# A change to a kernel

A Trainium2 kernel in Tile. Each change is traced through the code before it is run; then its result is given, and at the end why.

## The inputs

From the reference program:

~~~python
kernel_name = 'mk_seq_preln_d4_jaxref_r8_3be235'
~~~

The reference program's inputs, by name, type and shape:

~~~text
L0_attn_x: float32 [2, 1024, 128]
L0_attn_ln_g: float32 [128]
L0_attn_ln_b: float32 [128]
L0_attn_W_in: float32 [128, 512]
L0_attn_conv_w: float32 [256, 4]
L0_attn_conv_b: float32 [256]
L0_attn_W_xp: float32 [256, 40]
L0_attn_W_dt: float32 [8, 256]
L0_attn_b_dt: float32 [256]
L0_attn_A_log: float32 [256, 16]
L0_attn_D_param: float32 [256]
L0_attn_W_out: float32 [256, 128]
L0_attn_res_scale: float32 [1]
L0_ffn_wg: float32 [32, 128]
L0_ffn_w1: float32 [32, 128, 128]
L0_ffn_w2: float32 [32, 128, 128]
L0_ffn_w3: float32 [32, 128, 128]
L0_ffn_sw1: float32 [128, 128]
L0_ffn_sw2: float32 [128, 128]
L0_ffn_sw3: float32 [128, 128]
L1_attn_wq: float32 [128, 128]
L1_attn_w_down: float32 [128, 64]
L1_attn_wk_up: float32 [64, 128]
L1_attn_wv_up: float32 [64, 128]
L1_attn_wo: float32 [128, 128]
L1_ffn_router_w: float32 [128, 8]
L1_ffn_router_b: float32 [8]
L1_ffn_w1: float32 [8, 128, 512]
L1_ffn_b1: float32 [8, 512]
L1_ffn_w2: float32 [8, 512, 128]
L1_ffn_b2: float32 [8, 128]
L1_ffn_ow1: float32 [128, 512]
L1_ffn_ob1: float32 [512]
L1_ffn_ow2: float32 [512, 128]
L1_ffn_ob2: float32 [128]
L2_attn_Wq: float32 [128, 128]
L2_attn_Wk: float32 [128, 128]
L2_attn_Wv: float32 [128, 128]
L2_attn_Wo: float32 [128, 128]
L2_ffn_weight: float32 [128, 128]
L2_ffn_alpha: float32 [1]
L2_ffn_bias: float32 [128]
L3_attn_qkv_w: float32 [128, 384]
L3_attn_qkv_b: float32 [384]
L3_attn_qn_scale: float32 [8]
L3_attn_qn_bias: float32 [8]
L3_attn_kn_scale: float32 [8]
L3_attn_kn_bias: float32 [8]
L3_attn_ttt_gate: float32 [128, 512]
L3_attn_ttt_val: float32 [128, 512]
L3_attn_ttt_proj: float32 [512, 128]
L3_attn_proj_w: float32 [128, 128]
L3_attn_proj_b: float32 [128]
L3_ffn_router_w: float32 [7, 128]
L3_ffn_w_gate: float32 [7, 128, 512]
L3_ffn_w_up: float32 [7, 128, 512]
L3_ffn_w_down: float32 [7, 512, 128]
L3_ffn_sw_gate: float32 [1, 128, 512]
L3_ffn_sw_up: float32 [1, 128, 512]
L3_ffn_sw_down: float32 [1, 512, 128]
~~~

## The kernel

This version passes the check below. Parts that the changes do not touch are left out, as marked.

~~~python
from contextlib import ExitStack
import numpy as np
import concourse.bass as bass
import concourse.tile as tile
from concourse import mybir
from concourse.ap import dram_disjoint_views
F32 = mybir.dt.float32
BF16 = mybir.dt.bfloat16
I32 = mybir.dt.int32
AF = mybir.ActivationFunctionType
ALU = mybir.AluOpType
AX = mybir.AxisListType
# ... lines 13 to 15 left out
N = 2048
NT = N // P
D = 128
# ... lines 19 to 42 left out
def _constants():
    r = np.arange(P)
    parts = {}
    parts["ident"] = np.eye(P)
    parts["upper"] = (r[:, None] < r[None, :]).astype(np.float32)
    c = np.arange(192)
    for name, q, k in (("bandq", r[:, None], c[None, :] - 64), ("bandk", c[None, :], r[:, None])):
        parts[name] = np.where((k <= q) & (k >= q - 63), 0.0, NEG)
    page = np.arange(4)
    for name in ("rowq", "rowk"):
        parts[name] = np.zeros((P, P))
    parts["rowk"][0:3] = 1.0
    parts["rowq"][3:7] = (r[:, None] // 32 == page).T
    parts["rowk"][3:7] = np.where(r[:, None] // 32 > page, NEG, 0.0).T
    inv = 1.0 / 10000.0 ** (np.arange(0, 8, 2, dtype=np.float32) / 8)
    ang = np.outer(np.arange(L, dtype=np.float32), inv).astype(np.float32)
    parts["cos"] = np.tile(np.repeat(np.cos(ang).T, 2, 0), (16, 1))
    parts["sin"] = np.tile(np.repeat(np.sin(ang).T, 2, 0) * np.tile([-1.0, 1.0], 4)[:, None], (16, 1))
    parts["slot0"] = np.broadcast_to(np.arange(32) * 320 + 1, (P, 32))
    parts["slot1"] = np.broadcast_to(np.arange(8) * 160 + 1, (P, 8))
    parts["own"] = r[:, None] + 1 + P * np.arange(80)
    parts["tok"] = r[:, None] + P * np.arange(NT)
    parts["thr"] = np.broadcast_to(P * np.arange(NT), (P, NT))
    parts["plane"] = np.broadcast_to(N * np.arange(4) - 16 * N, (P, 4))
    parts["tile"] = np.broadcast_to(np.arange(38), (P, 38))
    return np.ascontiguousarray(
        np.concatenate([parts[n].astype(np.float32) for n, _ in _CONST_COLS], 1)
# ... lines 70 to 88 left out
class Route:
    E, CAP, K, HB = 32, 320, 4, NT // 2
    W = D + 2 * K + 1
    def __init__(self, net, pool, keep, h):
        self.net, self.nc, self.pool, self.h = net, net.nc, pool, h
        self.xf = keep.tile([P, self.HB, self.W], F32, tag="xf", name="xf")
        self.xfT = keep.tile([P, self.HB * P], F32, tag="xfT", name="xfT")
        self.idx = keep.tile([P, self.HB, self.K], I32, tag="idx", name="idx")
# ... lines 97 to 106 left out
        self.nc.gpsimd.tensor_copy(self.xf[:, :, self.W - 1 : self.W], net.tok[:, s].unsqueeze(2))
# ... lines 108 to 126 left out
    def apply(self, x):
# ... lines 128 to 132 left out
        for i in range(self.HB):
            src, out = self.half(x)[:, i, :], self.xf[:, i, 0:D]
# ... lines 135 to 138 left out
    def turn(self, t, g):
        for j in range(4):
            self.net.tr(t[:, j * P : (j + 1) * P], self.xf[:, 4 * g + j, 0:D])
        self.net.evac(self.xfT[:, g * CH : (g + 1) * CH], t)
    def logits(self, t):
        nc, E, HB = self.nc, self.E, self.HB
        lg = t[:, 0 : HB * E].rearrange("p (n e) -> p n e", n=HB)
        for i in range(HB):
            self.net.mm(lg[:, i, :], self.xfT[:, i * P : (i + 1) * P], self.wgT)
        sco, mx = self.sco, self.mx = self.tile("sco", E), self.tile("mx")
        nc.vector.tensor_reduce(mx, lg, AX.X, ALU.max)
        nc.vector.tensor_tensor(sco, lg, mx.unsqueeze(2).to_broadcast([P, HB, E]), ALU.subtract)
    def scores(self):
        self.nc.scalar.activation(self.sco, self.sco, AF.Exp)
    def choose(self):
        nc, net, E, HB = self.nc, self.net, self.E, self.HB
        sco, mx, full = self.sco, self.mx, [P, HB, E]
        nc.vector.tensor_reduce(mx, sco, AX.X, ALU.add)
        nc.vector.reciprocal(mx, mx)
        nc.vector.tensor_tensor(sco, sco, mx.unsqueeze(2).to_broadcast(full), ALU.mult)
        gm, ke, mk = self.tile("gm", 8), self.tile("ke", E), self.tile("mk", E)
        nc.vector.tensor_reduce(gm, sco.rearrange("p n (g e) -> p n g e", g=8), AX.X, ALU.max)
        kg, _ = net.topk_mask(gm, 4, 8, self.seg8, self.pool, "g")
        nc.vector.tensor_copy(
            ke.rearrange("p n (g e) -> p n g e", g=8), kg.unsqueeze(3).to_broadcast([P, HB, 8, 4])
        )
        nc.vector.tensor_tensor(mk, sco, ke, ALU.mult)
        nc.vector.scalar_tensor_tensor(mk, ke, -1.0, mk, ALU.add, ALU.add)
        self.sel, _ = net.topk_mask(mk, self.K, E, self.seg32, self.pool, "e")
    def count(self, t):
        n = self.HB * self.E
        sf = self.sel.rearrange("p n e -> p (n e)")
        self.net.mm(t[:, 0:n], self.net.upper, sf)
        self.net.mm(t[:, n:], self.net.ones, sf)
        c = self.pool.tile([P, 2, self.HB, self.E], F32, tag="cnt", name="cnt")
        self.nc.scalar.copy(c.rearrange("p k n e -> p (k n e)"), t)
        self.inc, self.tot = c[:, 0], c[:, 1]
    def place(self):
        nc, net, E, HB, K, CAP, xf, sco, sel = (
            self.nc, self.net, self.E, self.HB, self.K, self.CAP, self.xf, self.sco, self.sel,
        )
        full, four = [P, HB, E], [P, HB, K, E]
        pos, kp, v8 = self.tile("pos", E), self.tile("mk", E), self.tile("v8", 8)
        if self.h:
            nc.vector.tensor_copy(pos[:, 0, :], self.carry)
        else:
            nc.vector.memset(pos[:, 0, :], 0.0)
        for i in range(1, HB):
            nc.vector.tensor_tensor(pos[:, i, :], pos[:, i - 1, :], self.tot[:, i - 1, :], ALU.add)
        if self.h == 0:
            nc.vector.tensor_tensor(self.carry, pos[:, HB - 1, :], self.tot[:, HB - 1, :], ALU.add)
        nc.vector.tensor_tensor(pos, pos, self.inc, ALU.add)
        nc.vector.scalar_tensor_tensor(kp, pos, float(CAP), sel, ALU.is_lt, ALU.mult)
        nc.vector.tensor_tensor(pos, pos, net.slot0.unsqueeze(1).to_broadcast(full), ALU.add)
        nc.vector.tensor_tensor(pos, pos, kp, ALU.mult)
        for i in range(HB):
            nc.vector.max(v8[:, i, :], pos[:, i, :])
        v = xf[:, :, D : D + K]
        nc.vector.tensor_copy(v, v8[:, :, 0:K])
        f = self.tile("slf", K)
        nc.vector.tensor_scalar(f, v, 0.0, float(E * CAP + 1), ALU.is_equal, ALU.mult)
        nc.vector.scalar_tensor_tensor(f, v, -1.0, f, ALU.add, ALU.add)
        nc.vector.tensor_copy(self.idx, f)
        wt, ws, hit = self.tile("ke", E), self.tile("ws"), self.tile("hit", K, E)
        nc.vector.tensor_tensor(wt, sco, sel, ALU.mult)
        nc.vector.tensor_reduce(ws, wt, AX.X, ALU.add)
        nc.vector.tensor_scalar_add(ws, ws, 1e-9)
        nc.vector.reciprocal(ws, ws)
        nc.vector.tensor_tensor(wt, wt, ws.unsqueeze(2).to_broadcast(full), ALU.mult)
        nc.vector.tensor_tensor(hit, pos.unsqueeze(2).to_broadcast(four), v.unsqueeze(3).to_broadcast(four), ALU.is_equal)
# ... lines 209 to 214 stand in the diff
                    out=ins[(self.h * self.HB + i) * self.K + k],
                    out_offset=bass.IndirectOffsetOnAxis(ap=self.idx[:, i, k : k + 1], axis=0),
                    in_=self.xf[:, i, :],
                    in_offset=None,
                    bounds_check=self.E * self.CAP - 1,
                    oob_is_err=False,
                )
class Net:
    def __init__(self, ctx, tc, a, out):
        self.ctx, self.tc, self.nc, self.a, self.out = ctx, tc, tc.nc, a, out
        self.turn = 0
    def pool(self, ctx, name, bufs=1, **kw):
        return ctx.enter_context(self.tc.tile_pool(name=name, bufs=bufs, **kw))
    def psum(self, ctx, name, bufs=1):
        return self.pool(ctx, name, bufs, space=PSUM)
    def evac(self, out, in_):
        self.turn ^= 1
        if self.turn:
            self.nc.vector.tensor_copy(out, in_)
        else:
            self.nc.scalar.copy(out, in_)
    def mm(self, out, lhsT, rhs, start=True, stop=True):
        self.nc.tensor.matmul(out, lhsT, rhs, start=start, stop=stop)
    def tr(self, out, in_):
        n = in_.shape[0]
        self.nc.tensor.transpose(out, in_, self.ident[:n, :n])
    def row(self, pool, src, width, tag):
        t = pool.tile([P, width], F32, tag=tag, name=tag)
        self.nc.sync.dma_start(t, src.partition_broadcast(P))
        return t
    def ln_tiles(self, pool, tag):
        return (
            pool.tile([P, NT, 6], F32, tag=tag + "st", name=tag + "st"),
            pool.tile([P, NT, 2], F32, tag=tag + "mv", name=tag + "mv"),
            pool.tile([P, 2, NT], F32, tag=tag + "rs", name=tag + "rs"),
        )
    def ln_group(self, x, out, tiles, g):
        self.ln_stats(x, tiles, g)
        self.ln_apply(x, out, tiles, g)
    def ln_stats(self, x, tiles, g):
        nc = self.nc
        st, mv, rstd = tiles
        s = slice(4 * g, 4 * g + 4)
        for i in range(4 * g, 4 * g + 4):
            nc.vector.bn_stats(st[:, i, :], x[:, i, :])
            nc.vector.bn_aggr(mv[:, i, :], st[:, i, :])
        r = rstd[:, 0, s]
        nc.vector.tensor_scalar_add(r, mv[:, s, 1], EPS)
        nc.scalar.activation(r, r, AF.Sqrt)
    def ln_apply(self, x, out, tiles, g):
        nc = self.nc
        st, mv, rstd = tiles
        s = slice(4 * g, 4 * g + 4)
        r, m = rstd[:, 0, s], rstd[:, 1, s]
        nc.vector.reciprocal(r, r)
        nc.vector.scalar_tensor_tensor(m, mv[:, s, 0], -1.0, r, ALU.mult, ALU.mult)
        for i in range(4 * g, 4 * g + 4):
            if i % 2:
                nc.vector.tensor_scalar(
                    out[:, i, :], x[:, i, :], mv[:, i, 0:1], rstd[:, 0, i : i + 1],
                    ALU.subtract, ALU.mult,
                )
            else:
                nc.scalar.activation(
# ... lines 279 to 302 left out
        NT = vals.shape[1]
# ... lines 304 to 354 left out
        for g in range(4):
            nc.sync.dma_start(self.x[:, 4 * g : 4 * g + 4, :], xv[:, 4 * g : 4 * g + 4, :])
        tab = self.tab = c.tile([P, TAB], F32, tag="tab", name="tab")
        at = 0
        for n, w in _CONST_COLS[:-2]:
            setattr(self, n, tab[:, at : at + w])
            at += w
        self.eye = c.tile([P, P], BF16, tag="eye", name="eye")
        self.ones = c.tile([P, P], F32, tag="ones", name="ones")
        nc.gpsimd.memset(self.ones, 1.0)
        self.zeros = c.tile([P, 2, D], F32, tag="zeros", name="zeros")
        nc.gpsimd.memset(self.zeros, 0.0)
        self.nought = c.tile([48, 256], BF16, tag="nought", name="nought")
        nc.gpsimd.memset(self.nought, 0.0)
        self.wbig = self.pool(self.ctx, "wbig")
        self.dram = self.pool(self.ctx, "dram", space=DRAM)
        self.none = self.dram.tile([3, 4 * L], BF16, name="none", tag="none")
    def tables(self):
        self.nc.sync.dma_start(self.tab, self.a["consts"][:, 0:TAB])
        self.nc.vector.tensor_copy(self.eye, self.ident)
    def rows(self):
        self.xe0 = self.dram.tile([32 * 320, 137], F32, name="xe0", tag="xe0")
        self.oe0 = self.dram.tile([4 * N + 1, D], F32, name="oe0", tag="oe0")
        self.xe1 = self.dram.tile([8 * 160, D], F32, name="xe1", tag="xe1")
        self.oe1 = self.dram.tile([8 * 160 + 1, D], F32, name="oe1", tag="oe1")
        self.xe3 = self.dram.tile([38 * P, 133], F32, name="xe3", tag="xe3")
        self.oe3 = self.dram.tile([2 * N + 1, D], F32, name="oe3", tag="oe3")
    def zero_rows(self, zero, t, parts):
        nc = self.nc
        n, w = t.shape
        m = n // P // max(parts, 1)
        v = t[0 : n // P * P, :].rearrange("(p m) d -> p m d", p=P)
        for k in range(parts):
            nc.sync.dma_start(v[:, k * m : (k + 1) * m, :], zero[:, 0:w].unsqueeze(1).to_broadcast([P, m, w]))
        if n % P:
            nc.sync.dma_start(t[n - 1 : n, :], zero[0:1, 0:w])
    def big(self):
        return self.wbig.tile([P, 12288], F32, tag="wbig", name="wbig")
    def load_mamba(self, ctx):
        nc, a = self.nc, self.a
        keep = self.pool(ctx, "m_keep", side="right")
        first = ExitStack()
        early = self.pool(first, "m_early", side="right")
        ln = early.tile([P, 2], F32, tag="ln", name="ln")
        for n, name in enumerate(("ln_g", "ln_b")):
            nc.sync.dma_start(ln[:, n : n + 1], a["L0_attn_" + name].unsqueeze(1))
        self.tables()
        w_in = early.tile([P, 512], F32, tag="w_in", name="w_in")
        nc.sync.dma_start(w_in, a["L0_attn_W_in"])
        conv = early.tile([P, 4], F32, tag="conv", name="conv")
        nc.sync.dma_start(conv, a["L0_attn_conv_w"][P : 2 * P])
        vecs = keep.tile([P, 3, 2], F32, tag="vecs", name="vecs")
        nc.sync.dma_start(vecs[:, 0, :], a["L0_attn_conv_b"].rearrange("(h p) -> p h", p=P))
        taps = early.tile([P, P, 4], F32, tag="taps", name="taps")
        nc.sync.dma_start(taps, a["L0_attn_conv_w"][0:P].partition_broadcast(P))
        w_xp = early.tile([P, 2, 40], F32, tag="w_xp", name="w_xp")
        nc.sync.dma_start(w_xp, a["L0_attn_W_xp"].rearrange("(h p) r -> p h r", p=P))
        w_dt = early.tile([8, 256], F32, tag="w_dt", name="w_dt")
        nc.sync.dma_start(w_dt, a["L0_attn_W_dt"])
        for n, name in ((1, "b_dt"), (2, "D_param")):
            nc.sync.dma_start(vecs[:, n, :], a["L0_attn_" + name].rearrange("(h p) -> p h", p=P))
        am = keep.tile([P, 2, 16], F32, tag="am", name="am")
        nc.sync.dma_start(am, a["L0_attn_A_log"].rearrange("(h p) n -> p h n", p=P))
        w_out = keep.tile([P, 2, D], F32, tag="w_out", name="w_out")
        nc.sync.dma_start(w_out, a["L0_attn_W_out"].rearrange("(h p) d -> p h d", p=P))
# ... lines 420 to 426 stand in the diff
        G = L // CH
        w_u = early.tile([P, 4, P], F32, tag="w_u", name="w_u")
        nc.gpsimd.tensor_tensor(
            w_u, taps.rearrange("p e k -> p k e"), w_in[:, 0:P].unsqueeze(1).to_broadcast([P, 4, P]), ALU.mult
        )
        w_cb = early.tile([P, 2, 48], F32, tag="w_cb", name="w_cb")
        nc.gpsimd.memset(w_cb, 0.0)
        nc.gpsimd.tensor_copy(w_cb[:, :, 0:NS], w_xp[:, :, 24:40])
        nc.gpsimd.tensor_copy(w_cb[:, :, 32:48], w_xp[:, :, 8:24])
        nc.gpsimd.tensor_copy(zero[:, 0:1], w_u[:, 0, 0:1])
        nc.gpsimd.memset(zero, 0.0)
        self.zero_rows(zero, self.xe0, 4)
        u2 = keep.tile([P, 2, N], F32, tag="u2", name="u2")
        zs = keep.tile([P, 2, N], F32, tag="zs", name="zs")
        dt = keep.tile([P, 2, N], F32, tag="dt", name="dt")
        dtuT = keep.tile([P, NT, 256], F32, tag="dtuT", name="dtuT")
        bT = keep.tile([P, NT, NS], F32, tag="bT", name="bT")
        lw = keep.tile([P, 2, L], F32, tag="lw", name="lw")
        cd = self.dram.tile([NS, N], F32, name="cd", tag="cd")
        with first as ctx2:
            pa = self.pool(ctx2, "m_a", side="right")
            ps = self.psum(ctx2, "m_ps", bufs=4)
            ps2 = self.psum(ctx2, "m_ps2", bufs=2)
            h2 = pa.tile([P, NT, D], F32, tag="h2", name="h2")
            xnT = pa.tile([P, B, L + 3], F32, tag="xnT", name="xnT")
            up = pa.tile([P, B, L + 3], F32, tag="up", name="up")
            w8 = pa.tile([8, 256], F32, tag="w8", name="w8")
            w_f = pa.tile([P, 2, 256], F32, tag="w_f", name="w_f")
            nc.gpsimd.memset(xnT[:, :, 0:3], 0.0)
            nc.gpsimd.memset(up[:, :, 0:3], 0.0)
            both = [(b, hf) for b in range(B) for hf in range(2)]
            def cols(b, g):
                return slice(b * L + g * CH, b * L + (g + 1) * CH)
            st = pa.tile([P, NT, 6], F32, tag="st", name="st")
            mv = pa.tile([P, NT, 2], F32, tag="mv", name="mv")
            sca = pa.tile([P, 4, NT], F32, tag="sca", name="sca")
            cv = pa.tile([P, B, L], F32, tag="cv", name="cv")
            def moments(g):
                s = slice(4 * g, 4 * g + 4)
                for i in range(4 * g, 4 * g + 4):
                    nc.vector.bn_stats(st[:, i, :], x[:, i, :])
                    nc.vector.bn_aggr(mv[:, i, :], st[:, i, :])
                m, v = mv[:, s, 0], mv[:, s, 1]
                r, r2, mr, mr2 = (sca[:, k, s] for k in range(4))
                nc.vector.tensor_scalar_add(r, v, EPS)
                nc.scalar.activation(r, r, AF.Sqrt)
                nc.vector.reciprocal(r, r)
                nc.vector.tensor_tensor(r2, v, r, ALU.mult)
                nc.vector.tensor_tensor(r2, r2, r, ALU.mult)
                nc.vector.tensor_scalar_add(r2, r2, EPS)
                nc.scalar.activation(r2, r2, AF.Sqrt)
                nc.vector.reciprocal(r2, r2)
                nc.vector.scalar_tensor_tensor(mr, m, -1.0, r, ALU.mult, ALU.mult)
                nc.vector.tensor_tensor(mr2, mr, r2, ALU.mult)
                nc.vector.tensor_tensor(r2, r, r2, ALU.mult)
                nc.vector.tensor_scalar_add(r, r, 1.0)
            def apply(g):
                for i in range(4 * g, 4 * g + 4):
                    if i % 2:
                        nc.vector.tensor_scalar(
                            h2[:, i, :], x[:, i, :], sca[:, 1, i : i + 1], sca[:, 3, i : i + 1], ALU.mult, ALU.add
                        )
                    else:
                        nc.scalar.activation(
                            h2[:, i, :], x[:, i, :], AF.Identity,
# ... lines 492 to 602 left out
        with ExitStack() as ctx2:
# ... lines 604 to 644 left out
                if n == 0:
                    ys[hf] = ps_y.tile([P, L], F32, tag=f"y{hf}", name=f"y{hf}")
                hc = carried.pop(u)
                for g in range(G):
                    s = slice(g * CH, (g + 1) * CH)
                    self.mm(ys[hf][:, s], self.ident, hc[:, s], start=n == 0, stop=n == NS - 1)
            def close(b, hf):
                tok = slice(b * L, (b + 1) * L)
                yt = sc.tile([P, L], F32, tag="h", name="yt")
                nc.vector.scalar_tensor_tensor(
                    yt, u2[:, hf, tok], vecs[:, 2, hf : hf + 1], ys[hf], ALU.mult, ALU.add
                )
                nc.vector.tensor_tensor(zs[:, hf, tok], zs[:, hf, tok], yt, ALU.mult)
            def project(b, g):
                o = ps_b.tile([P, 4, D], F32, tag="b", name="o")
                for i in range(4):
                    for hf in range(2):
                        at = b * L + (4 * g + i) * P
                        self.mm(
                            o[:, i, :], zs[:, hf, at : at + P], w_out[:, hf, :],
                            start=hf == 0, stop=hf == 1,
                        )
                s = slice(b * TPB + 4 * g, b * TPB + 4 * g + 4)
                nc.vector.scalar_tensor_tensor(x[:, s, :], o, res, x[:, s, :], ALU.mult, ALU.add)
            def turn(hf):
                t = ps_b.tile([P, TPB, P], F32, tag="b", name="dtuT")
                for i in range(TPB):
                    self.tr(t[:, i, :], lw[:, hf, i * P : (i + 1) * P])
                self.evac(dtuT[:, TPB:NT, hf * P : (hf + 1) * P], t)
            def ring():
                return ps_b.tile([P, L], F32, tag="b", name="ring")
            def gate():
                t = ring()
                self.tr(t[:, 0:32], route.wg)
                nc.scalar.copy(route.wgT, t[:, 0:32])
            after = {4: [lambda: turn(0)], 8: [lambda: turn(1)], 34: [lambda: project(0, 0)], 35: [lambda: project(0, 1)]}
            if route:
                after.update({
                    32: [gate],
                    36: [lambda: route.stats(x, 0)],
                    37: [lambda: route.stats(x, 1)],
                    39: [route.roots],
                    40: [lambda: route.apply(x)],
                    42: [lambda: route.turn(ring()[:, 0:CH], 0)],
                    43: [lambda: route.turn(ring()[:, 0:CH], 1)],
                    45: [lambda: route.logits(ring()[:, 0:CH])],
                    46: [route.scores],
                    47: [route.choose],
                    53: [lambda: route.count(ring()[:, 0:CH])],
                    54: [route.place],
                })
            last = {u: (b, hf) for u, (b, n, hf) in enumerate(units) if n == NS - 1}
            eng = mybir.EngineType
            with tc.manual_schedule(engines={eng.PE, eng.Activation, eng.Pool}):
                for k in range(2):
                    scale(k, 0)
                    scale(k, 1)
                    make(k)
                for u in range(len(units)):
                    carry(u)
                    if u - 2 in last:
                        close(*last[u - 2])
                    if u + 2 < len(units):
                        make(u + 2)
                    if u:
# ... lines 710 to 715 stand in the diff
                    project(1, g)
    def moe0_first(self):
        room = self.big()
        safe = 2 * 4096 + 1024
        r = Route(self, Room(room[:, 0:5120]), Room(room[:, safe:]), 0)
        r.room, r.wg = room, r.pool.tile([32, D], F32, tag="wg", name="wg")
        return r
    def moe0(self, first, ins, begin_next=None):
        nc, tc, a, x = self.nc, self.tc, self.a, self.x
        E, CAP, K = 32, 320, 4
        W = D + 2 * K + 1
        room = first.room
        wts = room.rearrange("p (k e h) -> p k e h", k=3, e=E)
        w1, w3, w2 = wts[:, 0], wts[:, 1], wts[:, 2]
        with ExitStack() as ctx:
            po = self.pool(ctx, "e_one")
            wk = self.pool(ctx, "e_k", bufs=2)
            ps = self.psum(ctx, "e_ps", bufs=2)
            sw = po.tile([P, 3, P], F32, tag="sw", name="sw")
            for k, name in enumerate(("sw1", "sw3", "sw2")):
                nc.sync.dma_start(sw[:, k, :], a["L0_ffn_" + name])
            second = Route(self, po, po, 1)
            second.wgT, second.carry = first.wgT, first.carry
            zero = po.tile([P, W], F32, tag="zero", name="zero")
            nc.gpsimd.memset(zero, 0.0)
            def load(parts):
                for s, k in parts:
                    name = ("w1", "w3", "w2")[k]
                    nc.sync.dma_start(
                        wts[:, k, s : s + 8, :], a["L0_ffn_" + name][s : s + 8].rearrange("e d h -> d e h")
                    )
            outs = dram_disjoint_views(self.oe0, E * CAP // P)
            def shared(g):
                xfT = (first, second)[g // 2].xfT
                s = slice(g % 2 * CH, (g % 2 + 1) * CH)
                p1 = ps.tile([P, CH], F32, tag="p1", name="p1")
                p3 = ps.tile([P, CH], F32, tag="p3", name="p3")
                self.mm(p1, sw[:, 0, :], xfT[:, s])
                self.mm(p3, sw[:, 1, :], xfT[:, s])
                hs = wk.tile([P, CH], F32, tag="hs", name="hs")
                nc.scalar.activation(hs, p1, AF.Silu)
                nc.vector.tensor_tensor(hs, hs, p3, ALU.mult)
                o = ps.tile([P, 4, D], F32, tag="o", name="o")
                for j in range(4):
                    self.mm(o[:, j, :], hs[:, j * P : (j + 1) * P], sw[:, 2, :])
                s = slice(4 * g, 4 * g + 4)
                nc.vector.tensor_tensor(x[:, s, :], x[:, s, :], o, ALU.add)
            pairs = {}
            def take(q):
                xe = wk.tile([P, 5, W], F32, tag="xe", name="xe", bufs=4)
                nc.sync.dma_start(xe, self.xe0[q * 640 : (q + 1) * 640, :].rearrange("(n p) d -> p n d", p=P))
                xeT = wk.tile([P, 640], F32, tag="xeT", name="xeT")
                ta = ps.tile([P, CH], F32, tag="o", name="ta")
                tb = ps.tile([P, CH], F32, tag="o2", name="tb")[:, 0:P]
                for j in range(4):
                    self.tr(ta[:, j * P : (j + 1) * P], xe[:, j, 0:D])
                self.tr(tb, xe[:, 4, 0:D])
                nc.scalar.copy(xeT[:, 0:512], ta)
                nc.vector.tensor_copy(xeT[:, 512:640], tb)
                hit = wk.tile([P, 5, K], F32, tag="hit", name="hit")
                tmp = wk.tile([P, 5, K], F32, tag="tmp", name="tmp")
                w = self.last_w = wk.tile([P, 5], F32, tag="w", name="w", bufs=5)
                row = wk.tile([P, 5], F32, tag="row", name="row")
                dst = wk.tile([P, 5], I32, tag="dst", name="dst", bufs=5)
                own = self.own[:, 5 * q : 5 * q + 5]
                nc.vector.tensor_tensor(
                    hit, xe[:, :, D : D + K], own.unsqueeze(2).to_broadcast([P, 5, K]), ALU.is_equal
                )
                nc.vector.tensor_tensor(tmp, hit, xe[:, :, D + K : D + 2 * K], ALU.mult)
                nc.vector.tensor_reduce(w, tmp, AX.X, ALU.add)
                nc.vector.tensor_tensor(tmp, hit, self.plane.unsqueeze(1).to_broadcast([P, 5, K]), ALU.mult)
                nc.vector.tensor_reduce(row, tmp, AX.X, ALU.add)
                nc.vector.scalar_tensor_tensor(row, row, float(16 * N), xe[:, :, W - 1], ALU.add, ALU.add)
                nc.vector.tensor_scalar(dst, row, float(4 * N), None, ALU.min)
                pairs[q] = [xeT, w, dst]
            def into(q):
                xeT = pairs[q][0]
                hT = wk.tile([P, 640], F32, tag="hT", name="hT")
                for m in range(2):
                    e = 2 * q + m
                    s = slice(m * CAP, (m + 1) * CAP)
                    p1 = ps.tile([P, CH], F32, tag="p1", name="p1")
                    p3 = ps.tile([P, CH], F32, tag="p3", name="p3")
                    self.mm(p1[:, :CAP], w1[:, e, :], xeT[:, s])
                    self.mm(p3[:, :CAP], w3[:, e, :], xeT[:, s])
                    nc.scalar.activation(hT[:, s], p1[:, :CAP], AF.Silu)
                    nc.vector.tensor_tensor(hT[:, s], hT[:, s], p3[:, :CAP], ALU.mult)
                pairs[q][0] = hT
            def out_of(q):
                hT, w, dst = pairs.pop(q)
                oa = ps.tile([P, 4, D], F32, tag="o", name="oa")
                ob = ps.tile([P, CH], F32, tag="o2", name="ob")[:, 0:D]
                ea, eb = w2[:, 2 * q, :], w2[:, 2 * q + 1, :]
                self.mm(oa[:, 0, :], hT[:, 0:128], ea)
                self.mm(oa[:, 1, :], hT[:, 128:256], ea)
                self.mm(oa[0:64, 2, :], hT[:, 256:320], ea)
                self.mm(oa[64:128, 2, :], hT[:, 320:384], eb)
                self.mm(oa[:, 3, :], hT[:, 384:512], eb)
                self.mm(ob, hT[:, 512:640], eb)
                oe = wk.tile([P, 5, D], F32, tag="oe", name="oe", bufs=4)
                nc.vector.tensor_tensor(
                    oe[:, 0:4, :], oa, w[:, 0:4].unsqueeze(2).to_broadcast([P, 4, D]), ALU.mult
                )
                nc.scalar.activation(oe[:, 4, :], ob, AF.Copy, scale=w[:, 4:5])
                for j in range(5):
                    nc.gpsimd.indirect_dma_start(
                        out=outs[5 * q + j],
                        out_offset=bass.IndirectOffsetOnAxis(ap=dst[:, j : j + 1], axis=0),
                        in_=oe[:, j, :],
                        in_offset=None,
                        bounds_check=4 * N - 1,
                        oob_is_err=False,
                    )
# ... lines 829 to 841 stand in the diff
                r.roots()
                r.apply(x)
                for g in range(2):
                    r.turn(ps.tile([P, CH], F32, tag="o", name="tp"), g)
                r.logits(ps.tile([P, CH], F32, tag="o2", name="lg"))
                r.scores()
                r.choose()
                r.count(ps.tile([P, CH], F32, tag="o2", name="pos"))
                r.place()
                r.send(ins)
                for g in range(NCHUNK):
                    shared(g)
                load(late)
            begun = None
            with tc.manual_schedule(engines={eng.PE}):
                n = E // 2
                take(0)
                for q in range(n):
                    into(q)
                    if q + 1 < n:
                        take(q + 1)
                    out_of(q)
                    if q == 6 and begin_next:
                        begun = begin_next(self.last_w[0:1, 0:1])
            ov = self.oe0[0 : 4 * N, :].rearrange("(k n p) d -> p k n d", k=K, p=P)
            for g in range(NCHUNK):
                s = slice(4 * g, 4 * g + 4)
                for k in range(K):
                    r = wk.tile([P, 4, D], F32, tag="r", name="r", bufs=4)
                    nc.sync.dma_start(r, ov[:, k, s, :])
                    nc.vector.tensor_tensor(x[:, s, :], x[:, s, :], r, ALU.add)
        return begun
    def attn1_begin(self, ctx, after=None):
        nc, a = self.nc, self.a
        po = self.pool(ctx, "a_one", side="right")
        wo = po.tile([P, D], F32, tag="wo", name="wo")
        nc.sync.dma_start(wo, a["L1_attn_wo"])
        sets = []
        fixed = po.tile([7, 2, P], BF16, tag="fixed", name="fixed")
        if after is not None:
            nc.gpsimd.tensor_copy(fixed[0:1, :, 0:1], after.unsqueeze(1).to_broadcast([1, 2, 1]))
        nc.vector.tensor_copy(fixed[:, 0, :], self.rowq[0:7, :])
        nc.vector.tensor_copy(fixed[:, 1, :], self.rowk[0:7, :])
        for n in range(3):
            s = []
            for k, m in enumerate("qk"):
                t = po.tile([P, 4, L], BF16, tag=f"{m}s{n}", name=f"{m}s")
                nc.sync.dma_start(
                    t[72:79].rearrange("p j (i t) -> p (j i) t", t=P),
                    fixed[:, k : k + 1, :].to_broadcast([7, 4 * TPB, P]),
                )
                s.append(t)
            sets.append(s)
        stacks = self.stacks("a")
        nc.sync.dma_start(self.none.rearrange("r (p n) -> (r p) n", p=16), self.nought)
        wq = po.tile([P, 2, D], F32, tag="wq", name="wq")
        nc.sync.dma_start(wq[:, 0, :], a["L1_attn_wq"])
        wd = po.tile([P, 64], F32, tag="wd", name="wd")
        nc.sync.dma_start(wd, a["L1_attn_w_down"])
        wk = po.tile([64, 2, D], F32, tag="wk", name="wk")
        nc.sync.dma_start(wk[:, 0, :], a["L1_attn_wk_up"])
        wv = po.tile([64, D], F32, tag="wv", name="wv")
        nc.sync.dma_start(wv, a["L1_attn_wv_up"])
        cs = po.tile([P, 2, L], F32, tag="cs", name="cs")
        nc.scalar.dma_start(cs.rearrange("p k l -> p (k l)"), a["consts"][:, TAB : TAB + 2 * L])
        for w in (wq, wk):
# ... lines 908 to 1068 left out
    def split3(self, v, keys, g, stacks, pool):
        nc = self.nc
        hi, mid, lo = parts = [pool.tile([P, CH], BF16, tag=f"part{c}", name="part", bufs=4) for c in range(3)]
# ... lines 1072 to 1079 left out
        for c in range(5 if keys else 3):
            eng.dma_start(t[c, :, :, s], parts[c % 3])
# ... lines 1082 to 1130 left out
    def project1(self, o, wo, n, pw, ps):
        nc, x = self.nc, self.x
        st = {}
        def first():
# ... lines 1135 to 1144 left out
        def second():
# ... lines 1146 to 1153 left out
        return first, second, third
# ... lines 1155 to 1159 left out
        def piece(e, after=None):
# ... lines 1161 to 1169 left out
    def moe1(self, wts):
        nc, a, x = self.nc, self.a, self.x
        E, CAP = 8, 160
        w1, w2 = wts
        with ExitStack() as ctx:
# ... lines 1175 to 1189 left out
            xf = po.tile([P, NT, D], F32, tag="xf", name="xf")
            xfT = po.tile([P, N], F32, tag="xfT", name="xfT")
            vm = po.tile([P, NT], F32, tag="vm", name="vm")
            self.layernorm(x, xf, po, "l")
            with ExitStack() as ctx2:
# ... lines 1195 to 1197 left out
                self.transpose_tokens(xf, xfT, ps2)
# ... lines 1199 to 1217 left out
                views = dram_disjoint_views(self.xe1, NT)
                for i in range(NT):
                    nc.gpsimd.indirect_dma_start(
                        out=views[i],
                        out_offset=bass.IndirectOffsetOnAxis(ap=idx[:, i : i + 1], axis=0),
                        in_=xf[:, i, :],
# ... lines 1224 to 1251 left out
            nc.sync.dma_start(xe, self.xe1.rearrange("(n p) d -> p n d", p=P))
# ... lines 1253 to 1258 left out
            for e in range(E):
# ... lines 1260 to 1274 left out
                nc.sync.dma_start(self.oe1[e * CAP : e * CAP + 128, :], oe[:, 0, :])
                nc.sync.dma_start(self.oe1[e * CAP + 128 : (e + 1) * CAP, :], oe[:32, 1, :])
            for i in range(NT):
                gt = wk.tile([P, D], F32, tag="gt", name="gt", bufs=4)
                nc.gpsimd.indirect_dma_start(
                    out=gt,
                    out_offset=None,
                    in_=self.oe1,
# ... lines 1283 to 1494 left out
    def newton_schulz(self, accs, grad_scale, pool, ps_a, ps, ps_s):
        nc = self.nc
        ca, cb, cc = 3.4445, -4.775, 2.0315
        W = 512
# ... lines 1499 to 1606 left out
    def ttt(self):
        nc, a, x = self.nc, self.a, self.x
        H, HD, W = 16, 8, 512
# ... lines 1610 to 1779 left out
    def moe3(self, wts):
        nc, a, x, tc = self.nc, self.a, self.x, self.tc
        E, TL = 7, 38
        with ExitStack() as ctx:
# ... lines 1784 to 1794 left out
            xf = po.tile([P, NT, 133], F32, tag="xf", name="xf")
# ... lines 1796 to 1799 left out
            self.layernorm(x, xf[:, :, 0:D], po, "l")
            flat = wts.rearrange("p e k h -> p (e k h)")
            def turn(g):
                t = ps.tile([P, CH], F32, tag="tp", name="tp")
                for j in range(4):
                    self.tr(t[:, j * P : (j + 1) * P], xf[:, 4 * g + j, 0:D])
# ... lines 1806 to 1809 left out
            def route(sel, m8, inc, tot):
# ... lines 1811 to 1842 left out
                nc.gpsimd.tensor_copy(xf[:, :, D : D + 2], v)
# ... lines 1844 to 1853 left out
                for k in range(2):
                    nc.vector.tensor_tensor(hit, pos, v[:, :, k : k + 1].to_broadcast([P, NT, 8]), ALU.is_equal)
                    nc.vector.tensor_tensor(hit, hit, cw, ALU.mult)
                    nc.vector.tensor_reduce(xf[:, :, D + 2 + k], hit, AX.X, ALU.add)
                views = dram_disjoint_views(self.xe3, NT * 2)
                for i in range(NT):
                    for k in range(2):
                        nc.gpsimd.indirect_dma_start(
                            out=views[i * 2 + k],
                            out_offset=bass.IndirectOffsetOnAxis(ap=idx[:, i, k : k + 1], axis=0),
                            in_=xf[:, i, :],
# ... lines 1865 to 1900 left out
            outs = dram_disjoint_views(self.oe3, TL)
            none = float(4 * N)
            groups, tiles = {}, {}
            def take(q):
                m = min(4, TL - q)
                xe = wk.tile([P, 4, 133], F32, tag="xe", name="xe", bufs=3)
                nc.sync.dma_start(
                    xe[:, :m, :], self.xe3[q * P : (q + m) * P, :].rearrange("(n p) d -> p n d", p=P)
# ... lines 1909 to 1956 left out
                at, hT = tiles.pop(t)
                _, w, dst = groups[t // 4]
                o = ps.tile([P, 4, D], F32, tag="o", name="oe")[:, 0, :]
                for c in range(4):
                    self.mm(
                        o, hT[:, c * P : (c + 1) * P], flat[:, bass.ds(at + (2 * CH + c * P), P)],
                        start=c == 0, stop=c == 3,
                    )
                os_ = wk.tile([P, D], F32, tag="os", name="os", bufs=4)
                nc.scalar.activation(os_, o, AF.Copy, scale=w[:, t % 4 : t % 4 + 1])
                nc.gpsimd.indirect_dma_start(
                    out=outs[t],
                    out_offset=bass.IndirectOffsetOnAxis(ap=dst[:, t % 4 : t % 4 + 1], axis=0),
                    in_=os_,
                    in_offset=None,
                    bounds_check=2 * N - 1,
                    oob_is_err=False,
                )
            with tc.manual_schedule(engines={mybir.EngineType.PE}):
                t = ps.tile([P, CH], F32, tag="tp", name="rwp")
                self.tr(t[:, :E], rw)
                nc.vector.tensor_copy(rwT, t[:, :E])
                t = ps.tile([P, 4, NT, 8], F32, tag="o", name="rt")
                lg, inc, tot = t[:, 0], t[:, 1], t[:, 2]
                for g in range(NCHUNK + 1):
                    if g < NCHUNK:
                        turn(g)
                    if g:
                        for i in range(4 * g - 4, 4 * g):
                            self.mm(lg[:, i, 0:E], xfT[:, i * P : (i + 1) * P], rwT)
                sel, m8 = select(lg)
                for c in range(4):
                    hidden(0, c)
                sf = sel.rearrange("p n e -> p (n e)")
                self.mm(tot.rearrange("p n e -> p (n e)"), self.ones, sf)
                self.mm(inc.rearrange("p n e -> p (n e)"), self.upper, sf)
                nc.gpsimd.tensor_copy(xf[:, :, D + 4 : D + 5], self.tok.unsqueeze(2))
                route(sel, m8, inc, tot)
                for g in range(1, NCHUNK):
                    for c in range(4):
                        hidden(g, c)
                        if c == 1:
                            down(g - 1)
                down(NCHUNK - 1)
                take(0)
                for t in range(TL + 2):
                    if t < TL:
                        into(t)
                        if t % 4 == 2 and t + 2 < TL:
                            take(t + 2)
                    if 0 < t <= TL:
                        over(t - 1)
                    if t > 1:
                        out_of(t - 2)
            ov = self.oe3[0 : 2 * N, :].rearrange("(k n p) d -> p k n d", k=2, p=P)
            for g in range(NCHUNK):
                s = slice(4 * g, 4 * g + 4)
                r = wk.tile([P, 2, 4, D], F32, tag="r", name="r", bufs=4)
                nc.sync.dma_start(r[:, 0], ov[:, 0, s, :])
                nc.scalar.dma_start(r[:, 1], ov[:, 1, s, :])
                for k in range(2):
                    nc.vector.tensor_tensor(x[:, s, :], x[:, s, :], r[:, k], ALU.add)
    def run(self, stages):
        self.setup()
# ... lines 2021 to 2039 stand in the diff
                for r in (self.xe1, self.oe1, self.xe3, self.oe3):
                    self.zero_rows(self.zeros.rearrange("p k d -> p (k d)"), r, 1)
            if 2 in stages:
                self.attn1(ctx, begun, load1)
        if load1 and 2 not in stages:
            self.loaded, piece = load1()
            for e in range(8):
                piece(e)
        if 3 in stages:
            self.moe1(self.loaded)
        w3 = self.load_moe3() if 7 in stages else None
        if 4 in stages:
            self.attn2()
        if 5 in stages:
            self.ternary()
        if 6 in stages:
            self.ttt()
        if 7 in stages:
            self.moe3(w3)
        ov = self.out.rearrange("b l d -> (b l) d").rearrange("(n p) d -> p n d", p=P)
        for g in range(4):
            self.nc.sync.dma_start(ov[:, 4 * g : 4 * g + 4, :], self.x[:, 4 * g : 4 * g + 4, :])
def program(tc, a, out, stages=tuple(range(8))):
    with ExitStack() as ctx:
        Net(ctx, tc, a, out).run(stages)
def kernel(**inputs):
    import concourse.bacc as _bacc
    from concourse.bass_utils import run_bass_kernel_spmd as _run
    nc = _bacc.Bacc("TRN2", target_bir_lowering=False, num_devices=1)
    arrays, a = {}, {}
    def give(name, v):
        v = np.ascontiguousarray(v)
        arrays[f"in_{name}_dram"] = v
        return nc.dram_tensor(
            f"in_{name}_dram", v.shape, mybir.dt.from_np(v.dtype), kind="ExternalInput"
        ).ap()
    for name, v in inputs.items():
        a["x" if name == "L0_attn_x" else name] = give(name, v)
    a["consts"] = give("consts", _constants())
    out = nc.dram_tensor("out_0_dram", (B, L, D), F32, kind="ExternalOutput").ap()
    with tile.TileContext(nc) as tc:
        program(tc, a, out)
    r = _run(nc, [arrays], core_ids=[0])
    return r.results[0]["out_0_dram"]
~~~

## The check

Each version is built for the chip and then run in the instruction-level simulator with its race detector on. The run must end, and the outputs must be finite and agree with the reference within bounds. A version can fail by a data race, a semaphore race, a deadlock, NaN or inf, wrong values, a read of memory that it has not written, or a refusal by the build. The simulator fills memory that was never written with NaN and refuses most reads of bytes that still belong to an earlier tile. Tile gives a tile its slot at its first write; tiles of one tag take their slots in the order in which the code first writes them, while other ready work may be reordered; a deadlock over slots is found when the kernel is built.

## Change 1, to the kernel above

~~~diff
--- before.py
+++ after.py
@@ -209,6 +209,10 @@
         nc.vector.tensor_tensor(hit, hit, wt.unsqueeze(2).to_broadcast(four), ALU.mult)
         nc.vector.tensor_reduce(xf[:, :, D + K : D + 2 * K], hit, AX.X, ALU.add)
     def send(self, ins):
+        if self.h == 0:
+            self.nc.gpsimd.tensor_copy(
+                self.room[0:1, 5120:9216].rearrange("p (k c) -> p k c", c=1024)[:, :, 0], self.xf[0:1, 0:4, D + self.K]
+            )
         for i in range(self.HB):
             for k in range(self.K):
                 self.nc.gpsimd.indirect_dma_start(
@@ -420,7 +424,7 @@
         res = self.row(keep, a["L0_attn_res_scale"], 1, "res")
         zero = early.tile([P, 137], F32, tag="zero", name="zero")
         return keep, first, early, w_in, ln, taps, conv, vecs, w_xp, w_dt, am, res, w_out, zero
-    def mamba(self, weights, route=None):
+    def mamba(self, weights, route=None, ins=None):
         nc, tc, x = self.nc, self.tc, self.x
         keep, first, early, w_in, ln, taps, conv, vecs, w_xp, w_dt, am, res, w_out, zero = weights
         NS = 16
@@ -710,6 +714,8 @@
                         add(u - 1)
                     for f in after.get(u, ()):
                         f()
+                if route:
+                    route.send(ins)
                 add(len(units) - 1)
                 close(1, 1)
                 for g in range(G):
@@ -829,13 +835,6 @@
             eng = mybir.EngineType
             late = [(8, 2), (16, 2), (24, 2)]
             with tc.manual_schedule(engines={eng.PE, eng.Activation, eng.DVE, eng.Pool}):
-                nc.gpsimd.tensor_copy(
-                    room[0:1, 5120:9216].rearrange("p (k c) -> p k c", c=1024)[:, :, 0], first.xf[0:1, 0:4, D + K]
-                )
-                load([(s, k) for s in range(0, 32, 8) for k in range(3) if (s, k) not in late])
-                for t, parts in ((self.oe0, 4), (self.xe1, 1), (self.xe3, 2), (self.oe1, 0), (self.oe3, 0)):
-                    self.zero_rows(zero, t, parts)
-                first.send(ins)
                 r = second
                 r.stats(x, 0)
                 r.stats(x, 1)
@@ -2021,19 +2020,19 @@
         self.rows()
         with ExitStack() as ctx:
             if 0 in stages:
-                first = None
+                first = ins = None
                 weights = self.load_mamba(ctx)
                 if 1 in stages:
                     first = self.moe0_first()
                     self.nc.sync.dma_start(first.wg, self.a["L0_ffn_wg"])
-                self.mamba(weights, first)
+                    ins = dram_disjoint_views(self.xe0, NT * 4)
+                self.mamba(weights, first, ins)
             else:
                 self.tables()
         load1 = self.load_moe1 if 3 in stages else None
         with ExitStack() as ctx:
             begin = (lambda after: self.attn1_begin(ctx, after)) if 2 in stages else None
             if 1 in stages:
-                ins = dram_disjoint_views(self.xe0, NT * 4)
                 begun = self.moe0(first, ins, begin)
             else:
                 begun = begin(None) if begin else None
~~~

### Trace

1. The hunks, in the diff's order.
 - `send`: for `h == 0`, a Pool `tensor_copy` is put in front of the scatters. It reads `self.xf[0:1, 0:4, D + self.K]` and writes four elements of `self.room`.
 - `mamba` signature: gains `ins=None`.
 - `mamba` loop end: `route.send(ins)` stands after the loop over `units` and before `add(len(units) - 1)`, inside the manual schedule of PE, Activation and Pool.
 - `moe0`: seven lines go. These are the Pool copy, the `load([...])` of the parts not in `late`, the `zero_rows` loop over `oe0`, `xe1`, `xe3`, `oe1`, `oe3`, and `first.send(ins)`.
 - `run`: `ins = dram_disjoint_views(self.xe0, NT * 4)` moves in front of `self.mamba(...)`, and `first = ins = None` is set.

2. New names in `send`. `self.room` is set by `r.room, r.wg = room, ...` in `moe0_first`, which runs before `mamba`. The route with `h == 1` never reads it, because the copy is under `if self.h == 0`. The shapes: `room[0:1, 5120:9216]` is 4096 columns, split as k=4, c=1024, and `[:, :, 0]` gives [1, 4]. The source is [1, 4] at column 132 of `xf`, the first routing weight. Both operands are float32 in SBUF, which GpSimd may reach. This closes.

3. Are the bytes that `send` reads written by then? `route.place` is called from `after[54]`. With B = 2 batches, 16 states and 2 halves, the units run past 54, so `place` is traced before the loop ends. It writes `xf[:, :, D : D + K]`, `self.idx` and `xf[:, :, D + K : D + 2 * K]`. Column W-1 is written by `gpsimd.tensor_copy` with `net.tok`, in the class's earlier part. `apply` at unit 40 writes columns 0:D. Tile follows these accesses, so the scatters get their waits.

4. Could Pool's fixed order lock up? Pool would do the copy, then 8 * 4 = 32 scatters, then whatever `add(len(units) - 1)` and `close` give it. The copy waits for `place` on VectorE, which depends on work of units up to 54. Nothing before `place` depends on work traced after `send`. The order is consistent with program order on every manually scheduled engine, so no cycle appears.

5. Does the earlier making of `ins` lose the order against the zeroing of `xe0`? `self.zero_rows(zero, self.xe0, 4)` is called in `mamba`, now after the views exist. The body of `dram_disjoint_views` is not printed. The old `moe0` made `outs` from `self.oe0` before zeroing `oe0`, in the same relation, so the new order is not unusual for this code. The DMA queues themselves give no order between the sync writes and the Pool scatters; only a completion wait does, and whether the views carry it is not decided by the printed lines. This stays a small risk.

6. The removed loads. `wts = room.rearrange("p (k e h) -> p k e h", k=3, e=E)`: 12288 = 3 * 32 * 128. So w1 covers columns 0:4096, w3 covers 4096:8192 and w2 covers 8192:12288. The full set of parts is (s, k) for s in 0, 8, 16, 24 and k in 0, 1, 2, twelve in all. `late = [(8, 2), (16, 2), (24, 2)]` is three. The nine others were loaded only by the removed line: all of w1, all of w3, and w2 for experts 0 to 7. After the change the only call printed in `moe0` is `load(late)`, which fills columns 9216:12288.

7. Does anything else write columns 0:9216? The first route's keep space is `Room(room[:, 0:5120])` and its scratch is `Room(room[:, safe:])` with safe = 2 * 4096 + 1024 = 9216. So columns 0:5120 hold `xf`, `xfT`, `idx` and the like. Columns 5120:9216 get only the four elements on partition 0 at 5120, 6144, 7168 and 8192. `room` comes from `self.big()` in `moe0_first`. The `run` hunk adds no weight load, and `mamba` receives `weights`, `first` and `ins`, with no expert weights for the `ffn`. No line writes the rest.

8. The consumer, by hand.
 - q = 0: `into(0)` uses `w1[:, 0, :]`, columns 0:128, which hold route data, and `w3[:, 0, :]`, columns 4096:4224. Whether the keep Room reaches that far depends on left-out lines. The result is wrong at best. `out_of(0)` then uses `w2[:, 0, :]` at columns 8192:8320, where only one element of partition 0 was ever written. `self.mm(oa[:, 0, :], hT[:, 0:128], ea)` therefore streams bytes that no instruction wrote.
 - q = 4: e = 8 and `w3[:, 8, :]` is columns 5120:5248, again unwritten except for one element.
 - q = 15: e = 30 and 31 in w3 are columns 7936:8192, unwritten.
 The unwritten read is met as early as the first pair, on every schedule. `room` is the first tile of the `wbig` pool, which `setup` opens before any pool has closed, so it is a never-written read, not another tile's data.

9. The removed zeroing. In `run`, the remaining `zero_rows` loop over `xe1, oe1, xe3, oe3` stands in the `else` branch next to `begin(None)`, so with stage 1 on it is not executed. `xe1` has 1280 rows and is read in full by `nc.sync.dma_start(xe, self.xe1.rearrange(...))`; slots without a token stay unwritten. `oe1` has 1281 rows, and its last row was written only through `zero_rows` (1281 % 128 = 1). Rows of `oe0` for assignments dropped over capacity are read by `ov` without a write. These are further unwritten reads, some dependent on routing, all later than step 8.

10. Removed waits. The removed Pool copy touched each weight part's columns after `xf` was ready, which held the loads behind the route's data. The loads are gone, so there is nothing left to hold. `load(late)` still writes the scratch region from 9216 on, whose route users are `first`'s scratch tiles, inside the same tracked tile.

11. Ranking. Certain on every schedule: `out_of(0)` multiplies by w2 columns 8192:8448, which nothing filled. NaN in an output would be the consequence if the simulator lets the read through. The order question of step 5 is only possible. The forecast is a failure by a read of never-written memory, with NaN as the nearest alternative.

Verdict before the run: it reads memory that it has not written, or goes out of bounds (chance of passing: 2 in 100).

### Result

The version read memory that it had not written, or went out of bounds.

~~~text
RuntimeError: Attempt to read data for sbuf tensor wbig_115 (id: 23) accessed memory that's partially uninitialized
~~~

## Trying a fix

Steps 6 and 8 found this: `wbig_115` is, very likely, the `room` tile from `big()`, read as weights that nothing loaded. Step 9's unzeroed DRAM rows are the same slip. Both deleted statements must return to `moe0`; the copy and scatters stay in `send`.

~~~diff
--- before.py
+++ after.py
@@ -836,4 +836,7 @@
             late = [(8, 2), (16, 2), (24, 2)]
             with tc.manual_schedule(engines={eng.PE, eng.Activation, eng.DVE, eng.Pool}):
+                load([(s, k) for s in range(0, 32, 8) for k in range(3) if (s, k) not in late])
+                for t, parts in ((self.oe0, 4), (self.xe1, 1), (self.xe3, 2), (self.oe1, 0), (self.oe3, 0)):
+                    self.zero_rows(zero, t, parts)
                 r = second
                 r.stats(x, 0)
~~~

The nine parts fill columns 0:9216 and `load(late)` the rest; the five DRAM tensors get their zero rows again. The loads follow the last use of the first route's scratch in 0:5120, and its `xf` and `idx` sit from 9216 on. The remaining risk is the early scatter: views of `xe0` made before its zeroing, and 32 scatters in Pool's fixed order inside `mamba`. The views of `oe0` already precede their zeroing in the passing kernel. Chance of passing: 83 in 100.

The patched version passed the check.

The pass bears out that the missing `load` was the reported fault, since `zero_rows` writes only DRAM and the message names an SBUF tensor, and that the scatters can stand in `mamba`; no run tested `load` and `zero_rows` apart, and the patched version was not run on a chip. The patch cures the fault and gives up no part of the move. "must return to `moe0`" is too strong: a later-read buffer may be filled elsewhere. "the last use of the first route's scratch" rests on left-out lines, which place `wgT` and `carry`: the second route reads both after the loads. The passing kernel has the same order, and its values would come out wrong if either lay in 0:5120.

## Why change 1 failed

Here a read of never-written bytes was refused, by the check and its message. Before the change, the `load([...])` call in front of `first.send(ins)` wrote the bytes that the experts read. Which read is refused first cannot be told, since the layout of `Room` is left out.

A chip would be harmed too: the experts would multiply by route data and leftover SBUF bytes instead of `L0_ffn_w1`, `w3` and part of `w2`.

The trace in hindsight. Steps 6 and 8 decided it.

Step 7 swaps the two Rooms. The signature is `__init__(self, net, pool, keep, h)`, so `Room(room[:, 0:5120])` is the pool for scratch tiles, and `Room(room[:, safe:])` is the keep space that holds `xf`, `xfT` and `idx` from column 9216 on. Steps 8 and 10 repeat the swap, in "the keep Room reaches that far" and in "`first`'s scratch tiles". The range 5120:9216 lies outside both Rooms either way, so the verdict stands.

Step 10 is false: "touched each weight part's columns". The copy's elements are at 5120, 6144, 7168 and 8192, so it touches four of the nine parts: w3 from experts 8, 16 and 24, and w2 from expert 0. The copy was also moved into `send`, not removed.

Step 8 left the w3 read at 4096:4224 open; a w1 or w3 read in `into(0)` may be refused before the w2 read which step 11 ranks first. Step 5 rested on the unprinted `dram_disjoint_views`; the pass clears it in the simulator only. Step 9's second fault, the missing zeroing, is mended in the patched version, which restores those calls; no run shows it alone.

To carry over. When a block is removed because part of it moved elsewhere, list every other statement in it and find who now writes each buffer range before its first read; here the scatters and the Pool copy moved, but the weight loads and the zeroing vanished.
